# A change to a kernel

A Trainium2 kernel in raw Bass for eight cores. Each change is traced through the code before it is run; then its result is given, and at the end why.

## The inputs

From the reference program:

~~~python
kernel_name = 'mk_conv_seq_d2_conv_nchw64_r2_8c1685'
~~~

The reference program's inputs, by name, type and shape, before any split over the cores:

~~~text
x: float32 [32, 32, 32, 32]
L0_conv_pe_g: float32 [32]
L0_conv_pe_b: float32 [32]
L0_conv_norm1_g: float32 [2, 32]
L0_conv_norm1_b: float32 [2, 32]
L0_conv_qkv_w: float32 [2, 32, 96]
L0_conv_qkv_b: float32 [2, 96]
L0_conv_proj_w: float32 [2, 32, 32]
L0_conv_proj_b: float32 [2, 32]
L0_conv_rpb: float32 [2, 225, 8]
L0_conv_norm2_g: float32 [2, 32]
L0_conv_norm2_b: float32 [2, 32]
L0_conv_fc1_w: float32 [2, 32, 64]
L0_conv_fc1_b: float32 [2, 64]
L0_conv_fc2_w: float32 [2, 64, 32]
L0_conv_fc2_b: float32 [2, 32]
L1_conv_Wg: float32 [16, 32]
L1_conv_bg: float32 [16]
L1_conv_Wz: float32 [32, 16]
L1_conv_bz: float32 [32]
~~~

## The kernel

This version passes the check below. Parts that the changes do not touch are left out, as marked.

~~~python
from contextlib import ExitStack
import numpy as np
import concourse.bass as bass
from concourse import mybir
F32 = mybir.dt.float32
F32R = mybir.dt.float32r
ACT = mybir.ActivationFunctionType
ALU = mybir.AluOpType
AX_X = mybir.AxisListType.X
P = 128
CORES = 8
C, SIDE = 32, 32
QUAD = P // C
IMGS = QUAD
TOK = SIDE * SIDE
WS, SHIFT, NH = 8, 4, 8
HD = C // NH
WTOK = WS * WS
# ... lines 19 to 22 left out
HALF = 512
HALVES = TOK // HALF
# ... lines 25 to 27 left out
def shape_constants():
# ... lines 29 to 63 left out
    cls = np.zeros((P, 2, WTOK), f)
    off = np.zeros((P, 3, WTOK), f)
# ... lines 66 to 80 left out
def beside(cols):
    at, spans = 0, {}
    for name, a in cols.items():
        spans[name] = (at, at + a.shape[1])
# ... lines 85 to 89 left out
def lay_out(w):
# ... lines 91 to 95 left out
        for name, key, at in (("n1g", "norm1_g", 0), ("n1b", "norm1_b", 0), ("n2g", "norm2_g", 0), ("n2b", "norm2_b", 0),
                              ("qb", "qkv_b", 0), ("kb", "qkv_b", C), ("vb", "qkv_b", 2 * C), ("pb", "proj_b", 0),
                              ("f2b", "fc2_b", 0), ("f1b0_", "fc1_b", 0), ("f1b1_", "fc1_b", C)):
# ... lines 99 to 116 left out
    biases = np.stack([by_query, by_key], 1).reshape(2, 2, WTOK, NH * WTOK)
    return *beside(cols), biases
def build(nc, x, consts, spans, weights, places, biases, out):
    ctx = ExitStack()
    with ctx:
        def sb(name, shape, dt=F32, where=ctx):
            return where.enter_context(nc.sbuf_tensor(name, shape, dt))
        def sem(name):
            return ctx.enter_context(nc.semaphore(name))
        ps = ctx.enter_context(nc.psum_tensor("ps", [P, 8, HALF], F32))
        xa = sb("xa", [P, TOK])
        xb = sb("xb", [P, TOK])
        cst = sb("cst", [P, consts.shape[1]])
        def const(name):
            return cst[:, spans[name][0]:spans[name][1]]
        ident, centre = const("ident"), const("centre")
        img4, head8 = const("img4"), const("head8")
        mask = const("mask").rearrange("p (t m) -> p t m", t=3)
        wts = sb("wts", [P, weights.shape[1]])
        def v(name):
            return wts[:, places[name][0]:places[name][1]]
        byq = sb("byq", [P, 2, NH * WTOK])
        byk = sb("byk", [P, 2, NH * WTOK])
        bmq = sb("bmq", [P, 4, NH, WTOK], F32R)
        bst = sb("bst", [P, 2, NH * WTOK], F32R)
        byr = sb("byr", [P, NH * WTOK], F32R)
# ... lines 143 to 148 left out
        folds = sb("folds", [P, 2, 6])
# ... lines 150 to 173 left out
        rs = sb("rs", [P, HALVES, HALF])
        ge = sb("ge", [P, 2, 2, HALF])
        qm = sb("qm", [P, 2, 4, 2, WTOK], F32R)
        kbx = sb("kbx", [P, 2, 4, NH, WTOK], F32R)
        qx = sb("qx", [P, 2, 2, NH, WTOK])
        keyhot = sb("keyhot", [P, P], F32R)
        cls = sb("cls", [P, P], F32R)
        off = sb("off", [P, 3, WTOK], F32R)
# ... lines 182 to 187 left out
        mxx = sb("mxx", [P, 2, NH, WTOK], F32R)
        mneg = sb("mneg", [P, 2, 32])
        mrow = sb("mrow", [P, 32])
        ex = sb("ex", [P, 2, 4, HALF])
        e3 = ex[:].rearrange("p b t n -> p (b t) n")
        nd = sb("nd", [P, 2, 4, WTOK])
        lden = sb("lden", [P, 4 * WTOK])
        rden = sb("rden", [P, 2, 4, WTOK])
# ... lines 196 to 206 stand in the diff
            [sem(f"s_{n}{h}") for h in range(HALVES)]
            for n in "cen al sq var ln rstd norm aff f1 gelu half f2 mres".split()]
        (a_hs, a_qk, a_v, a_q32, a_k32, a_qm, a_kb, a_qx, a_vx, a_mx, a_red, a_mt, a_mxx, a_s, a_exp,
         a_pv, a_nd, a_den, a_ld, a_rden, a_ots, a_pr, a_res, a_kbd) = [sem("a_" + n) for n in (
             "hs qk v q32 k32 qm kb qx vx mx red mt mxx s exp pv nd den ld rden ots pr res kbd".split())]
        (n_hi, n_lo, n_mx, n_red, n_m8, n_mt, n_cr, n_g, n_gv, n_s, n_exp, n_pv, n_y, n_z, n_nd, n_rcp, n_tmp,
         n_res, n_zero) = [sem("n_" + n) for n in (
             "hi lo mx red m8 mt cr g gv s exp pv y z nd rcp tmp res zero".split())]
        n_ops = [sem(f"n_ops{i}") for i in range(QUAD)]
        n_c = [sem(f"n_c{u}") for u in range(HALVES * IMGS)]
        n_first = [sem(f"n_first{n}") for n in range(2)]
        n_xq = [sem(f"n_xq{u}") for u in range(HALVES * IMGS)]
        n_out = [sem(f"n_out{n}") for n in range(2)]
# ... lines 220 to 226 left out
        def half_cols(t, h):
            return t[:, h * HALF:(h + 1) * HALF]
# ... lines 229 to 236 left out
        def centred(pe, n, h, src):
            for j in range(QUAD):
                at = quarter(n, h, j)
                for i in range(QUAD):
                    r = slice(C * i, C * i + C)
                    mm = nc.tensor.matmul(centres[C * j:C * j + C, i], centre[r, r], src[r, at:at + P], start=True, stop=True)
            mm.then_inc(s_cen[h], 1)
        def variances(pe, n, h):
            pe.wait_ge(s_sq[h], n + 1)
            for i in range(QUAD):
                for j in range(QUAD):
                    r = slice(C * j, C * j + C)
                    mm = nc.tensor.matmul(spreads[C * i:C * i + C, j], share[r], sq[r, h, i * P:(i + 1) * P],
                                          start=True, stop=True)
            mm.then_inc(s_var[h], 1)
# ... lines 252 to 254 left out
        def between_pairs(pe, mm):
            pair_steps[0] += 1
            mm.then_inc(s_pair, 1)
            pe.wait_ge(s_pair, pair_steps[0])
        def centred_pairs(pe, n, h, src):
            for c in range(2):
                for j in range(QUAD):
                    at = quarter(n, h, j)
                    for i in (2 * c, 2 * c + 1):
                        r = slice(C * i, C * i + C)
                        mm = nc.tensor.matmul(ps[C * j:C * j + C, 2 + i % 2, P * c:P * c + P], centre[r, r], src[r, at:at + P],
# ... lines 266 to 268 left out
            mm.then_inc(s_cen[h], 1)
        def variances_pairs(pe, n, h):
            pe.wait_ge(s_sq[h], n + 1)
            for c in range(2):
                for i in range(QUAD):
                    for j in (2 * c, 2 * c + 1):
                        r = slice(C * j, C * j + C)
                        mm = nc.tensor.matmul(ps[C * i:C * i + C, 2 + j % 2, 2 * P + P * c:2 * P + P * c + P], share[r],
                                              sq[r, h, i * P:(i + 1) * P], start=True, stop=True)
                if c == 0:
                    between_pairs(pe, mm)
            mm.then_inc(s_var[h], 1)
# ... lines 281 to 284 left out
        def logs_pairs(act, n, h):
            act.wait_ge(s_var[h], n + 1)
            nc.scalar.activation(lnv[:, h].rearrange("p (c b t) -> p c b t", c=2, b=2), two_banks(2 * P), ACT.Ln,
                                 bias=const("eps")).then_inc(s_ln[h], 1)
# ... lines 289 to 295 stand in the diff
        def squares(act, n, h):
            act.wait_ge(s_cen[h], n + 1)
            nc.scalar.activation(sq[:, h].rearrange("p (i t) -> p i t", i=QUAD), centres, ACT.Square).then_inc(s_sq[h], 1)
        def logs(act, n, h):
            act.wait_ge(s_var[h], n + 1)
            nc.scalar.activation(lnv[:, h].rearrange("p (j t) -> p j t", j=QUAD), spreads, ACT.Ln,
                                 bias=const("eps")).then_inc(s_ln[h], 1)
        def reciprocals(act, n, h):
            act.wait_ge(s_ln[h], n + 1)
            after(act, s_norm[h], n)
            nc.scalar.activation(rs[:, h], lnv[:, h], ACT.Exp, scale=-0.5).then_inc(s_rstd[h], 1)
# ... lines 307 to 309 left out
        def normalised(dve, n, h, src, dst):
            dve.wait_ge(s_rstd[h], n + 1)
            at = quarter(n, h, 0)
            count = min(HALF, TOK - at)
            for first, to, size in ((at, 0, count), (0, count, HALF - count)):
                if size:
                    o = slice(h * HALF + to, h * HALF + to + size)
# ... lines 317 to 326 stand in the diff
            nc.scalar.add_instruction(mybir.InstLoadActFuncSet(name=nc.get_next_instruction_name(), act_func_set_id=number))
        def hidden(h, f):
            return ps[:, (2, 4)[h] + f, :]
        def folded(blk, h):
            first = 2 if h == 0 or blk == 0 else 6
            return ps[:, first:first + 2, 0:HALF // 2]
        def expand(pe, blk, h):
            pe.wait_ge(s_norm[h], 2 * blk + 3)
            for i in range(QUAD):
                for f in range(2):
                    r, o = slice(C * i, C * i + C), C * ((i + f) % QUAD)
                    at = 3 * C + C * f
                    mm = nc.tensor.matmul(hidden(h, f)[o:o + C], level[r, blk, at:at + C], half_cols(hn, h)[r],
                                          start=True, stop=True)
            mm.then_inc(s_f1[h], 1)
# ... lines 342 to 345 left out
        def contract(pe, blk, h):
            pe.wait_ge(s_gelu[h], 2 * blk + 2)
            for first in range(2):
                for i in range(QUAD):
                    for part in range(2):
                        f = (first + part) % 2
                        g = C * ((i + f) % QUAD)
                        mm = nc.tensor.matmul(folded(blk, h)[C * i:C * i + C, part], v(f"r2{blk}")[g:g + C, C * f:C * f + C],
                                              ge[g:g + C, h, f, part * (HALF // 2):(part + 1) * (HALF // 2)],
                                              start=(first == 0), stop=(first == 1))
                if first == 0:
                    mm.then_inc(s_half[h], 1)
                    pe.wait_ge(s_half[h], blk + 1)
            mm.then_inc(s_f2[h], 1)
        def mlp_residual(dve, blk, h):
            dve.wait_ge(s_f2[h], blk + 1)
            if blk == 1:
                for part in range(2):
                    at = (h * HALF + part * (HALF // 2) + SHIFT * SIDE) % TOK
                    pieces = [(at, 0, min(HALF // 2, TOK - at))]
                    if at + HALF // 2 > TOK:
                        pieces.append((0, TOK - at, at + HALF // 2 - TOK))
                    for first, to, size in pieces:
                        own = xb[:, first:first + size]
                        op = nc.vector.scalar_tensor_tensor(own, folded(blk, h)[:, part, to:to + size], v("f2b1"), own, ALU.add, ALU.add)
                op.then_inc(s_mres[h], 1)
                return
            for part in range(2):
                o = slice(h * HALF + part * (HALF // 2), h * HALF + (part + 1) * (HALF // 2))
                bank, from_rows, to_rows = [t.rearrange("p (y x) -> p y x", x=SIDE) for t in (folded(blk, h)[:, part], xa[:, o], xb[:, o])]
                for x0, x1, tx in ((SHIFT, SIDE, 0), (0, SHIFT, SIDE - SHIFT)):
                    op = nc.vector.scalar_tensor_tensor(to_rows[:, :, tx:tx + x1 - x0], bank[:, :, x0:x1], v("f2b0"),
                                                        from_rows[:, :, x0:x1], ALU.add, ALU.add)
            op.then_inc(s_mres[h], 1)
# ... lines 380 to 409 left out
        def att_tensor(pe, u0, n, mlp, ahead, src):
            blk = u0 // n
            end = u0 + n
            late_tokens = u0 + 2 if blk == 1 else None
            def values(u, b, keyed):
                pe.wait_ge(a_hs, u + 1)
# ... lines 416 to 421 left out
            def queries_keys(u, b):
                pe.wait_ge(a_hs, u + 1)
# ... lines 424 to 426 left out
                after(pe, a_res, u - 3 if u == end - 1 else u - 4)
# ... lines 428 to 430 left out
            def max_scores(u, b, at):
                t = TILES[at]
                if at == 0:
# ... lines 434 to 439 stand in the diff
                        pe.wait_ge(a_kbd, blk + 1)
                after(pe, a_red, 4 * u + at - 1)
                nc.tensor.matmul(ps[:, 2 + at % 2, :], qm[:, b, t].rearrange("p j n -> p (j n)"),
                                 kbx[:, b, t].rearrange("p h m -> p (h m)"), start=True, stop=True).then_inc(a_mx, 1)
# ... lines 444 to 466 left out
            def sums(u, b):
# ... lines 468 to 471 left out
                for i in range(IMGS):
                    for e in range(2):
                        for g in range(4):
                            h = 2 * g + e
                            mm = nc.tensor.matmul(po[32 * g:32 * g + 32, WTOK * i:WTOK * i + WTOK], vx[:, b, i, h, :],
                                                  ex[:, b, i, WTOK * h:WTOK * h + WTOK], start=(e == 0), stop=(e == 1))
                mm.then_inc(a_pv, 1)
# ... lines 479 to 482 left out
            def project(u, b, valued):
                pe.wait_ge(a_ots, u + 1)
                pe.wait_ge(a_vx, valued)
                if not last_of_block(u):
                    after(pe, a_res, u)
                for w in range(2):
                    for i in range(IMGS):
                        mm = nc.tensor.matmul(ppr(u)[C * i:C * i + C, w, :], wp[:, blk, w, :], ots[:, b, i, :],
                                              start=True, stop=True)
                mm.then_inc(a_pr, 1)
            def first_half_norm(part):
                if part == 0:
                    pe.wait_ge(a_res, u0 + n // 2)
                    pe.wait_ge(a_mxx, end - 1)
# ... lines 497 to 499 left out
            def second_half_norm(part):
                if part == 0:
                    pe.wait_ge(s_mres[1], 1)
                    centred_pairs(pe, 3, 1, xb)
                else:
                    variances_pairs(pe, 3, 1)
# ... lines 506 to 513 stand in the diff
            max_scores(u0, 0, 2)
            max_scores(u0, 0, 3)
            queries_keys(u0 + 1, 1)
            ahead(2)
            for u in range(u0, end):
                b = u % 2
                late = u >= end - 3
                waiting = late_tokens is not None and u == u0
                if u == end - 2:
# ... lines 523 to 525 left out
                else:
                    exp_scores(u, b, lambda part: None)
                if late:
# ... lines 529 to 535 stand in the diff
                    pe.wait_ge(s_ln[0], mlp + 1)
                if waiting:
                    pe.wait_ge(s_ln[1], 4)
                max_scores(u + 1, 1 - b, 0)
                max_scores(u + 1, 1 - b, 1)
# ... lines 541 to 546 stand in the diff
                max_scores(u + 1, 1 - b, 3)
                if blk == 0 and u == u0:
                    pe.wait_ge(s_fold, FOLDED)
                sums(u, b)
                if waiting:
                    queries_keys(u + 2, b)
                if u - 2 >= u0 and not late:
                    project(u - 2, b, min(u + 2, end))
# ... lines 555 to 567 stand in the diff
        def att_scalar(act, u0, n, mlp, ahead):
            blk = u0 // n
            end = u0 + n
# ... lines 571 to 606 left out
            def sums_copy(u, b):
                act.wait_ge(a_pv, u + 1)
                after(act, a_ots, u - 1)
                nc.scalar.activation(nd[:, b].rearrange("p i n -> p (i n)"), po, ACT.Copy).then_inc(a_nd, 1)
# ... lines 611 to 630 left out
            for u in range(u0, end):
# ... lines 632 to 647 left out
                if u + 2 < end and not waiting:
# ... lines 649 to 651 left out
                if u + 1 < end:
                    values(u + 1, 1 - b)
                if u + 2 < end and not waiting:
                    max_queries(u + 2, b)
# ... lines 656 to 661 stand in the diff
                if u == end - 2:
                    for f in range(2):
# ... lines 664 to 667 left out
            invert_sums(end - 1, 1)
            if blk == 0:
                deviations(act, 3, 0)
        def att_vector(dve, u0, n, tokens, mlp, ahead):
            rows = tokens[:].rearrange("p (y x) -> p y x", x=SIDE)
            blk = u0 // n
            end = u0 + n
            def spread(u, b):
                dve.wait_ge(a_q32, u + 1)
                after(dve, a_s, 4 * u - 4)
                nc.vector.tensor_tensor(
                    qx[:, b], q32[:, b].unsqueeze(2).broadcast_to([P, 2, NH, WTOK]),
                    head8.unsqueeze(1).unsqueeze(3).broadcast_to([P, 2, NH, WTOK]), ALU.mult).then_inc(a_qx, 1)
# ... lines 681 to 702 left out
            def max_spread(u, b):
# ... lines 704 to 707 left out
                nc.vector.tensor_tensor(mxx[:, b].rearrange("p h (s n) -> p (h s) n", s=2),
                                        turned_rows(u).unsqueeze(1).broadcast_to([P, 2 * NH, 32]),
                                        const("hsel").unsqueeze(2).broadcast_to([P, 2 * NH, 32]),
                                        ALU.mult).then_inc(a_mxx, 1)
            def residual(u):
                it, b = divmod(u - u0, 2)
                dve.wait_ge(a_pr, u + 1)
                for w in range(2):
                    window = ppr(u)[:, w, :].rearrange("p (r s) -> p r s", s=WS)
                    for r, count, y in strip(blk, it):
                        at = rows[:, y:y + count, 16 * b + 8 * w:16 * b + 8 * w + 8]
                        op = nc.vector.scalar_tensor_tensor(at, window[:, r:r + count], fold(blk, 3), at,
                                                            ALU.add, ALU.add)
                op.then_inc(a_res, 1)
# ... lines 722 to 725 left out
                maxima(u0, 0, at)
            max_spread(u0, 0)
# ... lines 728 to 733 stand in the diff
                    spread(u + 1, 1 - b)
                if u >= end - 3:
                    residual(u - 2)
                if u + 1 < end:
                    for at in range(4):
                        if u == end - 2 and at == 3:
                            normalised(dve, mlp, 0, tokens, hn)
                        maxima(u + 1, 1 - b, at)
# ... lines 742 to 756 stand in the diff
            def stage(u, it, keyed):
                pool.wait_ge(s_norm[half_of(blk, u)], norm + 1)
# ... lines 759 to 767 left out
                op.then_inc(a_hs, 1)
            def spread(u, b, staged):
                pool.wait_ge(a_k32, u + 1)
                after(pool, a_mx, 4 * u - 4)
                pool.wait_ge(a_hs, staged)
# ... lines 773 to 779 left out
            def normalise(u, b, spreads):
# ... lines 781 to 783 left out
                nc.gpsimd.tensor_tensor(ots[:, b], nd[:, b], rden[:, b], ALU.mult).then_inc(a_ots, 1)
# ... lines 785 to 809 left out
        def pool_settle(pool, op):
            pool_steps[0] += 1
            op.then_inc(p_set, 1)
# ... lines 813 to 837 stand in the diff
                nc.vector.tensor_scalar(wp[:, blk, j, :], pfold(blk)[:, 16:16 + C], const("jsel")[:, j:j + 1], None, ALU.mult)
            nc.vector.tensor_scalar(fold(blk, 0), pfold(blk)[:, 0:1], v(f"qb{blk}"), SCALE, ALU.add, ALU.mult)
            for c, name in ((1, "kb"), (2, "vb"), (4, "f1b0_"), (5, "f1b1_")):
                op = nc.vector.tensor_scalar(fold(blk, c), pfold(blk)[:, c:c + 1], v(f"{name}{blk}"), None, ALU.add)
            op.then_inc(s_fold, 1)
        def fold_last(dve, blk):
            dve.wait_ge(s_foldmm, 4)
            nc.vector.tensor_scalar(fold(blk, 3), pvalue(blk), v(f"pb{blk}"), None, ALU.add).then_inc(s_fold, 1)
        def weights_pool(pool, blk):
            own = img4.unsqueeze(2).broadcast_to([P, QUAD, C])
# ... lines 848 to 852 left out
        def gains(pool, blk):
# ... lines 854 to 856 left out
            nc.gpsimd.tensor_scalar(g[:, 3 * C:], v(f"r1{blk}"), v(f"n2g{blk}"), 0.0, ALU.mult, ALU.add).then_inc(s_gain, 1)
        def plevel(blk):
            return ps[:, 1, 256 * blk:256 * blk + 3 * C + HID]
        def level_tensor(pe):
            pe.wait_ge(s_gain, 2)
            for blk in range(2):
                mm = nc.tensor.matmul(plevel(blk), centre, gained[:, blk], start=True, stop=True)
            mm.then_inc(s_lvl, 1)
        def level_copies(act):
            act.wait_ge(s_lvl, 1)
            for blk in range(2):
                nc.scalar.activation(level[:, blk], plevel(blk), ACT.Copy).then_inc(s_level, 1)
# ... lines 869 to 876 left out
        def attention_onehots(dve):
# ... lines 878 to 880 left out
            for a in range(2):
                other = slice(64 - 64 * a, 128 - 64 * a)
                one = const("onehot")[other].unsqueeze(1).broadcast_to([64, 4, 2 * WTOK])
                op = nc.vector.tensor_copy(
                    qm[other].rearrange("p b (w a) x n -> p (b w) a (x n)", a=2)[:, :, a], one)
            op.then_inc(s_onehot, 1)
        def bias_masked(kind):
            to, plain = bmq[:, kind], byq[:, 1].rearrange("p (h m) -> p h m", h=NH)
            if kind == 3:
# ... lines 890 to 912 stand in the diff
                to = kbx[other].rearrange("p b (w a) h m -> p b a w (h m)", a=2)[:, b, a, ws]
                biases_of = bmq[other, kind].rearrange("p h m -> p (h m)").unsqueeze(1)\
                    .broadcast_to([64, ws.stop - ws.start, NH * WTOK])
                sp.dma_start(to.bitcast(F32), biases_of.bitcast(F32)).then_inc(s_biask[b], 16)
        def value_weights(pool):
            pool_settle(pool, nc.gpsimd.tensor_tensor(wg1[:], v("wg"), const("gone"), ALU.add))
            pool_settle(pool, nc.gpsimd.tensor_copy(wghi[:], wg1[:]))
            pool_settle(pool, nc.gpsimd.tensor_tensor(wglo[:], wg1[:], wghi[:].bitcast(F32), ALU.subtract))
            gp = const("gpart")
            nc.gpsimd.tensor_scalar(wgt[:], wghi[:].bitcast(F32), gp[:, 0:1], 0.0, ALU.mult, ALU.add)
            pool_settle(pool, nc.gpsimd.tensor_scalar(wgu[:], wglo[:].bitcast(F32), gp[:, 1:2], 0.0, ALU.mult, ALU.add))
            nc.gpsimd.tensor_tensor(gw[:], wgt[:], wgu[:], ALU.add).then_inc(s_gw, 1)
        def split(dve, h):
            dve.wait_ge(s_mres[h], 2)
            for first, count, to in turned(h):
                at = h * HALF + to
                op = nc.vector.tensor_copy(hi4[:, at:at + count], xb[:, first:first + count])
            op.then_inc(n_hi, 1)
            dve.wait_ge(n_hi, h + 1)
            for first, count, to in turned(h):
                at = h * HALF + to
                op = nc.vector.tensor_tensor(lo4[:, at:at + count], xb[:, first:first + count],
                                             hi4[:, at:at + count].bitcast(F32), ALU.subtract)
            op.then_inc(n_lo, 1)
# ... lines 937 to 944 left out
        py = ps[:, 6, :]
# ... lines 946 to 963 left out
        def nl_tensor(pe):
# ... lines 965 to 975 left out
            def max_rows(u):
# ... lines 977 to 980 left out
                nc.tensor.transpose(pm, m8[:, u % 2, :], ident).then_inc(n_mt, 1)
            def values(i):
                pe.wait_ge(n_cr, 2 * i + 1)
                for m in range(BLOCKS):
                    mm = nc.tensor.matmul(pg[:, m, :], lop[:, i, m * P:(m + 1) * P], gw[:], start=True, stop=True)
                mm.then_inc(n_g, 1)
# ... lines 987 to 992 left out
            def sums(u, q):
# ... lines 994 to 997 left out
                for s in range(QUEUED):
                    nb = QUEUED * q + s
                    mm = nc.tensor.matmul(py[C * s:C * s + C, :], gv[:, u // 2 % 2, nb, :], e3[:, nb, :],
                                          start=(q == 0), stop=(q == 1))
                mm.then_inc(n_pv, 1)
            def finish(u):
# ... lines 1004 to 1008 left out
                for o, w in ((pnum, v("wz")), (pden, const("den"))):
                    for q in range(QUAD):
                        mm = nc.tensor.matmul(o[C * q:C * q + C, :], w, ys[:, u % 2, q * P:(q + 1) * P],
# ... lines 1012 to 1083 left out
        def nl_scalar(act):
            def shift_rows(u):
                act.wait_ge(n_mt, u + 1)
                nc.scalar.activation(cr[:, u % 2, :], pm, ACT.Copy).then_inc(n_cr, 1)
            def copy_values(i):
                act.wait_ge(n_g, i + 1)
                after(act, n_pv, 4 * (i - 1))
                nc.scalar.activation(gv[:, i % 2], pg, ACT.Copy).then_inc(n_gv, 1)
            def copy_sums(u):
                act.wait_ge(n_pv, 2 * u + 2)
                after(act, n_z, u - 1)
                nc.scalar.activation(ys[:, u % 2, :], py, ACT.Copy).then_inc(n_y, 1)
            def copy_result(u):
                act.wait_ge(n_z, u + 1)
                after(act, n_tmp, u - 1)
                nc.scalar.activation(nd2[:, u % 2, :], ps[:, 7, 0:2 * P], ACT.Copy).then_inc(n_nd, 1)
# ... lines 1100 to 1116 left out
        def nl_pool(pool):
            def finish(u):
                pool.wait_ge(n_rcp, 2 * u + 2)
                after(pool, n_res, u - 1)
                nc.gpsimd.tensor_tensor(tmp[:, u % 2, :], nd2[:, u % 2, 0:P], rcp[:, u % 2, :], ALU.mult).then_inc(n_tmp, 1)
                pool.wait_ge(n_tmp, u + 1)
                pool.wait_ge(n_xq[u], 16 * QUAD)
# ... lines 1124 to 1131 left out
        def nl_sync(sp):
            def operands(i, at=slice(0, TOK)):
                r = slice(C * i, C * i + C)
                for dst, parts in ((lop, (hi4, lo4, hi4)), (rop, (hi4, hi4, lo4))):
                    for n, part in enumerate(parts):
                        sp.dma_start(dst[C * n:C * n + C, i, at].bitcast(F32), part[r, at].bitcast(F32)).then_inc(n_ops[i], 16)
            def shift_row(u):
                sp.wait_ge(n_cr, u + 1)
# ... lines 1140 to 1142 left out
            def beside(u):
                i = u // 2
                for q in range(QUAD):
                    y = image_rows(u, q)
                    sp.dma_start(xq[C * q:C * q + C, u, :], xb[C * i:C * i + C, y * SIDE:y * SIDE + P]).then_inc(n_xq[u], 16)
            def store(u):
                sp.wait_ge(n_res, u + 1)
                for q in range(QUAD):
                    y = image_rows(u, q)
                    sp.dma_start(out[u // 2, :, y:y + ROWS, :], res[C * q:C * q + C, u % 2]).then_inc(n_out[u % 2], 16)
            sp.wait_ge(n_lo, 1)
# ... lines 1154 to 1156 left out
            sp.wait_ge(n_lo, 2)
# ... lines 1158 to 1164 left out
            for u in range(PARTS):
                if u + 3 < PARTS:
                    shift_row(u + 3)
                if u < IMGS:
                    beside(2 * u + 1)
# ... lines 1170 to 1176 stand in the diff
        @block.sync
# ... lines 1178 to 1190 stand in the diff
            bias_rows(sp, 1, slice(0, 1), PLAIN)
            bias_rows(sp, 1, slice(1, 2), RIGHT)
            sp.wait_ge(p_mask, 4)
            sp.wait_ge(a_mx, 4 * (TOTAL - 3))
            bias_rows(sp, 0, slice(0, 2), BELOW)
            sp.wait_ge(a_mx, 4 * (TOTAL - 2))
            bias_rows(sp, 1, slice(0, 1), BELOW)
            bias_rows(sp, 1, slice(1, 2), BOTH)
            nl_sync(sp)
            for n in range(2):
                sp.wait_ge(n_out[n], 16 * QUAD * PARTS // 2)
        @block.gpsimd
        def _(pool):
            pool_settle(pool, attention_zeros(pool))
            pool.wait_ge(s_const, CONST_LOADED)
            pool.wait_ge(s_wts, 16)
# ... lines 1207 to 1209 left out
            pool.wait_ge(s_rest, 16)
            weights_pool(pool, 0)
            def between(u):
                if u == 2:
                    pool.wait_ge(a_kb, 2 * (u + 3))
                    weights_pool(pool, 1)
                    pool.wait_ge(s_wset, 2)
# ... lines 1217 to 1222 stand in the diff
                for n, kind in enumerate(((PLAIN, RIGHT), (BELOW, BOTH))[u - (UNITS0 - 2)]):
                    bias_masked(kind).then_inc(p_mask, 1)
                    pool.wait_ge(p_mask, 2 * (u - (UNITS0 - 2)) + n + 1)
# ... lines 1226 to 1228 left out
            pool.wait_ge(s_gw, 1)
            def rows_beside(u):
                tile, i = ((lop, 1.0), (rop, 0.0))[u % 2], u // 2
                if i < IMGS:
                    pool.wait_ge(a_kb, 2 * min(UNITS0 + u + 3, 2 * UNITS0))
                    pool.wait_ge(a_hs, min(UNITS0 + u + 4, 2 * UNITS0))
# ... lines 1235 to 1240 left out
        def _(pe):
            pe.wait_ge(s_const, CONST_LOADED)
            keep_clock(1, 2)
            pe.wait_ge(s_x[0], 16)
            centred(pe, 0, 0, xa)
            keep_clock(1, 1)
            variances(pe, 0, 0)
            centred_aligned(pe, 0)
            pe.wait_ge(s_x[1], 16)
# ... lines 1250 to 1263 stand in the diff
            centred_aligned(pe, 1)
            pe.wait_ge(s_level, 2)
            pe.wait_ge(s_wset, 1)
            def first_scores(step):
                if step == 0:
                    pe.wait_ge(s_aff[1], 1)
                    pe.wait_ge(s_ln[1], 1)
# ... lines 1271 to 1276 stand in the diff
                else:
                    pe.wait_ge(s_ind, 1)
                    pe.wait_ge(s_bst, 1)
                    pe.wait_ge(s_ln[1], 2)
            att_tensor(pe, 0, UNITS0, 2, first_scores, xa)
            pe.wait_ge(a_res, UNITS0)
            pe.wait_ge(s_ln[0], 4)
            centred(pe, 2, 1, xa)
            pe.wait_ge(s_wset, 2)
# ... lines 1286 to 1302 stand in the diff
            pe.wait_ge(s_gw, 1)
            max_scores_ahead, rest = nl_tensor(pe)
            for m in range(AHEAD - 1):
                max_scores_ahead(m)
            contract(pe, 1, 1)
            max_scores_ahead(AHEAD - 1)
            keep_clock(3, 10)
            rest()
        @block.scalar
        def _(act):
            x_q = x.rearrange("i c h w -> (i c) (h w)")
            for h in range(HALVES):
                act.dma_start(half_cols(xa, h), x_q[:, h * HALF:(h + 1) * HALF]).then_inc(s_x[h], 16)
            for r in range(2):
                act.dma_start(byq[64 * r:64 * r + 64, 0], biases[0, 0]).then_inc(s_bq0, 16)
# ... lines 1318 to 1321 left out
            squares(act, 0, 1)
            level_copies(act)
            squares(act, 1, 0)
# ... lines 1325 to 1339 stand in the diff
            def second_half(step):
                if step == 0:
                    deviations(act, 2, 1)
# ... lines 1343 to 1358 left out
        def _(dve):
            attention_onehots(dve)
            dve.wait_ge(s_wts, 16)
            embedded(dve, 0)
            dve.wait_ge(s_rest, 16)
            for blk in range(2):
# ... lines 1365 to 1371 stand in the diff
                    for blk in range(2):
                        fold_last(dve, blk)
            att_vector(dve, 0, UNITS0, xa, 2, first_folds)
            normalised(dve, 3, 0, xb, xa)
            def second_half(step):
                if step == 0:
                    normalised(dve, 2, 1, xa, hn)
                elif step == 1:
                    mlp_residual(dve, 0, 1)
# ... lines 1381 to 1389 left out
def kernel(**inputs):
# ... lines 1391 to 1393 left out
    consts, spans = shape_constants()
# ... lines 1395 to 1403 left out
    columns, places, biases = lay_out(named)
    weights = give("weights_dram", columns)
    biases = give("biases_dram", biases)
# ... lines 1407 to 1411 left out
~~~

## The check

Each version is built for the chip and then run in the instruction-level simulator with its race detector on. The run must end, and the outputs must be finite and agree with the reference within bounds. A version can fail by a data race, a semaphore race, a deadlock, NaN or inf, wrong values, a read of memory that it has not written, or a refusal by the build. The simulator fills memory that was never written with NaN and refuses most reads of bytes that still belong to an earlier tile.

## Change 1, to the kernel above

~~~diff
--- before.py
+++ after.py
@@ -196,11 +196,12 @@
         ots = sb("ots", [P, 2, 4, WTOK])
         s_const = sem("s_const")
         s_x = [sem(f"s_x{h}") for h in range(HALVES)]
-        s_wts, s_rest, s_bm, s_biask = (
-            sem("s_wts"), sem("s_rest"), sem("s_bm"), [sem(f"s_biask{b}") for b in range(2)])
-        p_set, p_mask, s_onehot, s_ind, s_gw, s_bq0, s_bk0 = [sem(n) for n in (
-            "p_set", "p_mask", "s_onehot", "s_ind", "s_gw", "s_bq0", "s_bk0")]
-        s_byk, s_byhi, s_bst = sem("s_byk"), sem("s_byhi"), sem("s_bst")
+        s_wts, s_rest, s_late, s_bm, s_biask = (
+            sem("s_wts"), sem("s_rest"), sem("s_late"), sem("s_bm"), [sem(f"s_biask{b}") for b in range(2)])
+        p_set, p_mask, s_onehot, s_ind, s_gw, s_bq0 = [sem(n) for n in (
+            "p_set", "p_mask", "s_onehot", "s_ind", "s_gw", "s_bq0")]
+        s_byk, s_bk0 = [[sem(f"{n}{b}") for b in range(2)] for n in ("s_byk", "s_bk0")]
+        s_byhi, s_bst = sem("s_byhi"), sem("s_bst")
         s_foldmm, s_fold, s_set, s_pair = sem("s_foldmm"), sem("s_fold"), sem("s_set"), sem("s_pair")
         s_wset, s_gain, s_lvl, s_level, s_byr = [sem(n) for n in "s_wset s_gain s_lvl s_level s_byr".split()]
         (s_cen, s_al, s_sq, s_var, s_ln, s_rstd, s_norm, s_aff, s_f1, s_gelu, s_half, s_f2, s_mres) = [
@@ -289,7 +290,9 @@
         def aligned(h):
             return ps[:, 2 + h, :]
         def centred_aligned(pe, h):
-            nc.tensor.matmul(aligned(h), centre, half_cols(xa, h), start=True, stop=True).then_inc(s_al[h], 1)
+            for part in range(2):
+                at = slice(part * (HALF // 2), (part + 1) * (HALF // 2))
+                nc.tensor.matmul(aligned(h)[:, at], centre, half_cols(xa, h)[:, at], start=True, stop=True).then_inc(s_al[h], 1)
         def keep_clock(bank, n):
             for _ in range(n):
                 nc.tensor.matmul(ps[:, bank, 0:P], centre, centre, start=True, stop=True)
@@ -317,10 +320,13 @@
                     op = nc.vector.tensor_tensor(dst[:, o], src[:, first:first + size], rs[:, h, to:to + size], ALU.mult)
             op.then_inc(s_norm[h], 1)
         def embedded(dve, h):
-            dve.wait_ge(s_al[h], 1)
             dve.wait_ge(s_rstd[h], 1)
-            nc.vector.scalar_tensor_tensor(half_cols(xa, h), aligned(h), v("pe_g"), rs[:, h], ALU.mult, ALU.mult)\
-                .then_inc(s_norm[h], 1)
+            for part in range(2):
+                at = slice(part * (HALF // 2), (part + 1) * (HALF // 2))
+                dve.wait_ge(s_al[h], part + 1)
+                op = nc.vector.scalar_tensor_tensor(half_cols(xa, h)[:, at], aligned(h)[:, at], v("pe_g"), rs[:, h, at],
+                                                    ALU.mult, ALU.mult)
+            op.then_inc(s_norm[h], 1)
             dve.wait_ge(s_norm[h], 1)
             nc.vector.tensor_scalar(half_cols(xa, h), half_cols(xa, h), v("pe_b"), None, ALU.add).then_inc(s_aff[h], 1)
         def table(number):
@@ -434,6 +440,8 @@
                     pe.wait_ge(a_qm, u + 1)
                     pe.wait_ge(a_kb, 2 * u + 1)
                     after(pe, s_biask[b], bias_query_loads(u))
+                if at == 0 and u < 2:
+                    pe.wait_ge(s_bk0[b], 32)
                 if at == 2:
                     pe.wait_ge(a_kb, 2 * u + 2)
                     if u == u0:
@@ -506,8 +514,6 @@
             values(u0, 0, u0)
             queries_keys(u0, 0)
             ahead(0)
-            if blk == 0:
-                pe.wait_ge(s_bk0, 64)
             max_scores(u0, 0, 0)
             max_scores(u0, 0, 1)
             ahead(1)
@@ -529,7 +535,8 @@
                     project(u - 2, b, u + 1)
                 if u == end - 1:
                     denominators(u - 1, 1 - b)
-                    contract(pe, blk, 0)
+                    if blk == 0:
+                        contract(pe, blk, 0)
                     sums(u, b)
                     break
                 if u == end - 2:
@@ -541,6 +548,8 @@
                 if u + 2 < end and not waiting:
                     queries_keys(u + 2, b)
                 max_scores(u + 1, 1 - b, 2)
+                if u == 1:
+                    pe.wait_ge(s_late, 16)
                 if u > u0:
                     denominators(u - 1, 1 - b)
                 values(u + 1, 1 - b, u + 2 if waiting else min(u + 3, end))
@@ -555,13 +564,15 @@
                 if u == end - 2:
                     pe.wait_ge(a_red, 4 * end)
                     expand(pe, blk, 0)
+            project(end - 2, 0, end)
             if blk == 0:
                 pe.wait_ge(s_mres[0], 1)
                 centred(pe, 3, 0, xb)
             denominators(end - 1, 1)
             if blk == 0:
                 variances(pe, 3, 0)
-            project(end - 2, 0, end)
+            else:
+                contract(pe, blk, 0)
             project(end - 1, 1, end)
             if blk == 0:
                 keep_clock(3, 2)
@@ -656,6 +667,11 @@
                 if u == end - 2:
                     table(GELU)
                 sums_copy(u, b)
+                if u == 2:
+                    bias_high(act, 1)
+                    act.wait_ge(s_late, 16)
+                    nc.scalar.activation(cls[:], const("cls"), ACT.Copy)
+                    nc.scalar.activation(off[:], const("off").rearrange("p (t n) -> p t n", t=3), ACT.Copy)
                 if waiting:
                     staged(u + 2, b)
                     max_queries(u + 2, b)
@@ -728,6 +744,8 @@
             ahead(1)
             for u in range(u0, end):
                 b = u % 2
+                if u == 3:
+                    bias_low(dve, 1)
                 if u0 <= u - 3 and u < end - 2:
                     residual(u - 3)
                 if u + 1 < end:
@@ -742,15 +760,17 @@
                         if u == u0 and at == 0:
                             ahead(2)
                     max_spread(u + 1, 1 - b)
-            mlp_residual(dve, blk, 0)
-            if blk == 1:
-                split(dve, 0)
+            if blk == 0:
+                mlp_residual(dve, blk, 0)
+            residual(end - 2)
             dve.wait_ge(a_rden, end)
             dve.wait_ge(a_nd, end)
             dve.wait_ge(a_ots, end - 1)
             nc.vector.tensor_tensor(ots[:, 1], nd[:, 1], rden[:, 1], ALU.mult).then_inc(a_ots, 1)
-            residual(end - 2)
             residual(end - 1)
+            if blk == 1:
+                mlp_residual(dve, blk, 0)
+                split(dve, 0)
         def att_pool(pool, u0, n, normed, norm, between):
             rows = normed[:].rearrange("p (y x) -> p y x", x=SIDE)
             blk = u0 // n
@@ -813,25 +833,20 @@
             pool.wait_ge(p_set, pool_steps[0])
         def pfold(blk):
             return ps[:, 3, 64 * blk:64 * blk + 64]
-        def fold_product(blk, to, w, vector):
-            for i in range(QUAD):
-                mm = nc.tensor.matmul(pfold(blk)[C * i:C * i + C, to:to + 1], w, vector, start=True, stop=True)
-            return mm
+        def fold_product(out, w, vector):
+            return nc.tensor.matmul(out, w.unsqueeze(1).broadcast_to([C, QUAD, C]), vector, start=True, stop=True)
         def pvalue(blk):
             return ps[:, 1, 200 + 256 * blk:201 + 256 * blk]
         def fold_tensor(blk):
             nc.tensor.matmul(pfold(blk)[:, 16:16 + C], const("sel")[0:C, :], v(f"rp{blk}")[0:C, :], start=True, stop=True)
             for c in range(3):
-                fold_product(blk, c, v(f"rq{blk}")[0:C, c * C:(c + 1) * C], v(f"n1b{blk}")[0:C])
+                fold_product(pfold(blk)[:, c:c + 1], v(f"rq{blk}")[0:C, c * C:(c + 1) * C], v(f"n1b{blk}")[0:C])
             for f in range(2):
-                mm = fold_product(blk, 4 + f, v(f"r1{blk}")[0:C, f * C:(f + 1) * C], v(f"n2b{blk}")[0:C])
+                mm = fold_product(pfold(blk)[:, 4 + f:5 + f], v(f"r1{blk}")[0:C, f * C:(f + 1) * C], v(f"n2b{blk}")[0:C])
             mm.then_inc(s_foldmm, 1)
         def fold_values(pe, blk):
             pe.wait_ge(s_fold, 2)
-            for i in range(QUAD):
-                mm = nc.tensor.matmul(pvalue(blk)[C * i:C * i + C], v(f"rp{blk}")[0:C, :], folds[0:C, blk, 2:3],
-                                      start=True, stop=True)
-            mm.then_inc(s_foldmm, 1)
+            fold_product(pvalue(blk), v(f"rp{blk}")[0:C, :], folds[0:C, blk, 2:3]).then_inc(s_foldmm, 1)
         def fold_vector(dve, blk):
             dve.wait_ge(s_foldmm, 2)
             for j in range(2):
@@ -890,23 +905,21 @@
                 return nc.gpsimd.tensor_copy(to, plain)
             return nc.gpsimd.tensor_tensor(
                 to, plain, mask[:, kind].unsqueeze(1).broadcast_to([P, NH, WTOK]), ALU.add)
-        def bias_high(act):
-            act.wait_ge(s_byk, 64)
-            nc.scalar.activation(bst[:], byk[:], ACT.Copy).then_inc(s_byhi, 1)
-        def bias_low(dve):
-            dve.wait_ge(s_byhi, 1)
-            nc.vector.tensor_tensor(bst[64:P], byk[64:P], bst[64:P].bitcast(F32), ALU.subtract).then_inc(s_bst, 1)
+        def bias_high(act, blk):
+            act.wait_ge(s_byk[blk], 32)
+            nc.scalar.activation(bst[:, blk], byk[:, blk], ACT.Copy).then_inc(s_byhi, 1)
+        def bias_low(dve, blk):
+            dve.wait_ge(s_byhi, blk + 1)
+            nc.vector.tensor_tensor(bst[64:P, blk], byk[64:P, blk], bst[64:P, blk].bitcast(F32), ALU.subtract).then_inc(s_bst, 1)
         def bias_by_query(pool):
             pool.wait_ge(s_bq0, 32)
             nc.gpsimd.tensor_copy(byr[:], byq[:, 0]).then_inc(s_byr, 1)
-        def bias_rows_plain(sp):
-            sp.wait_ge(s_byr, 1)
+        def bias_rows_plain(sp, b):
             for a in range(2):
                 other = slice(64 - 64 * a, 128 - 64 * a)
-                for b in range(2):
-                    to = kbx[other].rearrange("p b (w a) h m -> p b a w (h m)", a=2)[:, b, a]
-                    sp.dma_start(to.bitcast(F32), byr[other].unsqueeze(1).broadcast_to([64, 2, NH * WTOK]).bitcast(F32))\
-                        .then_inc(s_bk0, 16)
+                to = kbx[other].rearrange("p b (w a) h m -> p b a w (h m)", a=2)[:, b, a]
+                sp.dma_start(to.bitcast(F32), byr[other].unsqueeze(1).broadcast_to([64, 2, NH * WTOK]).bitcast(F32))\
+                    .then_inc(s_bk0[b], 16)
         def bias_rows(sp, b, ws, kind):
             for a in range(2):
                 other = slice(64 - 64 * a, 128 - 64 * a)
@@ -1170,7 +1183,7 @@
                 store(u)
         block = ctx.enter_context(nc.Block())
         TOTAL = 2 * UNITS0
-        FIRST_CONSTS = spans["img4"][0]
+        FIRST_CONSTS, LATE_CONSTS = spans["img4"][0], spans["ident"][0]
         CONST_LOADED = 16
         RIGHT, BELOW, BOTH, PLAIN = range(4)
         FOLDED = 4
@@ -1178,13 +1191,18 @@
         def _(sp):
             sp.dma_start(cst[:, 0:FIRST_CONSTS], consts[:, 0:FIRST_CONSTS]).then_inc(s_const, 16)
             sp.dma_start(wts[:], weights).then_inc(s_wts, 16)
-            sp.dma_start(cst[:, FIRST_CONSTS:], consts[:, FIRST_CONSTS:]).then_inc(s_rest, 16)
-            for n in range(2):
-                for r in range(2):
-                    sp.dma_start(byk[64 * r:64 * r + 64, n], biases[n, 1]).then_inc(s_byk, 16)
+            sp.dma_start(cst[:, FIRST_CONSTS:LATE_CONSTS], consts[:, FIRST_CONSTS:LATE_CONSTS]).then_inc(s_rest, 16)
+            for r in range(2):
+                sp.dma_start(byk[64 * r:64 * r + 64, 0], biases[0, 1]).then_inc(s_byk[0], 16)
+            sp.wait_ge(s_byr, 1)
+            bias_rows_plain(sp, 0)
+            sp.wait_ge(a_hs, 1)
+            bias_rows_plain(sp, 1)
+            sp.dma_start(cst[:, LATE_CONSTS:], consts[:, LATE_CONSTS:]).then_inc(s_late, 16)
+            for r in range(2):
+                sp.dma_start(byk[64 * r:64 * r + 64, 1], biases[1, 1]).then_inc(s_byk[1], 16)
             for r in range(2):
                 sp.dma_start(byq[64 * r:64 * r + 64, 1], biases[1, 0]).then_inc(s_bm, 16)
-            bias_rows_plain(sp)
             sp.wait_ge(p_mask, 2)
             sp.wait_ge(a_mx, 4 * UNITS0)
             bias_rows(sp, 0, slice(0, 2), PLAIN)
@@ -1217,6 +1235,7 @@
                 if u < UNITS0 - 2:
                     return
                 pool.wait_ge(s_bm, 32)
+                pool.wait_ge(s_late, 16)
                 pool.wait_ge(a_kb, 2 * UNITS0)
                 pool.wait_ge(a_hs, UNITS0)
                 pool.wait_ge(a_ots, u - 1)
@@ -1250,14 +1269,13 @@
             pe.wait_ge(s_ln[0], 1)
             centred(pe, 0, 1, xa)
             level_tensor(pe)
-            pe.wait_ge(s_rest, 16)
-            for blk in range(2):
-                fold_tensor(blk)
             pe.wait_ge(s_aff[0], 1)
             pe.wait_ge(s_sq[1], 1)
             centred(pe, 1, 0, xa)
-            keep_clock(2, 1)
+            pe.wait_ge(s_rest, 16)
+            fold_tensor(0)
             variances(pe, 1, 0)
+            fold_tensor(1)
             pe.wait_ge(s_ln[0], 2)
             variances(pe, 0, 1)
             pe.wait_ge(s_fold, 2)
@@ -1271,6 +1289,7 @@
                     centred(pe, 1, 1, xa)
                     for blk in range(2):
                         fold_values(pe, blk)
+                    keep_clock(2, 6)
                     pe.wait_ge(s_onehot, 1)
                 elif step == 1:
                     variances(pe, 1, 1)
@@ -1286,17 +1305,22 @@
             def second_half(step):
                 if step == 0:
                     variances(pe, 2, 1)
-                    keep_clock(3, 3)
+                    keep_clock(1, 12)
                 elif step == 1:
                     pe.wait_ge(s_ln[1], 3)
+                    keep_clock(1, 4)
                     expand(pe, 0, 1)
                 else:
+                    keep_clock(1, 6)
                     pe.wait_ge(a_mxx, UNITS0 + 1)
                     contract(pe, 0, 1)
+                    pe.wait_ge(s_bst, 2)
             att_tensor(pe, UNITS0, UNITS0, 4, second_half, xb)
             pe.wait_ge(a_res, 2 * UNITS0)
             centred(pe, 4, 1, xb)
+            keep_clock(0, 2)
             variances(pe, 4, 1)
+            keep_clock(0, 8)
             pe.wait_ge(s_ln[1], 5)
             expand(pe, 1, 1)
             pe.wait_ge(n_zero, 2 * IMGS)
@@ -1325,15 +1349,14 @@
             deviations(act, 1, 0)
             deviations(act, 0, 1)
             act.wait_ge(s_rest, 16)
-            bias_high(act)
+            bias_high(act, 0)
             nc.scalar.activation(ind[:], const("ind").rearrange("p (t n) -> p t n", t=4), ACT.Copy).then_inc(s_ind, 1)
             act.wait_ge(s_fold, 1)
             act.wait_ge(s_onehot, 1)
             def first_constants(step):
                 if step == 0:
                     squares(act, 1, 1)
-                    nc.scalar.activation(cls[:], const("cls"), ACT.Copy)
-                    nc.scalar.activation(off[:], const("off").rearrange("p (t n) -> p t n", t=3), ACT.Copy)
+                else:
                     deviations(act, 1, 1)
             att_scalar(act, 0, UNITS0, 2, first_constants)
             squares(act, 2, 1)
@@ -1365,7 +1388,7 @@
                 fold_vector(dve, blk)
             normalised(dve, 1, 0, xa, xb)
             embedded(dve, 1)
-            bias_low(dve)
+            bias_low(dve, 0)
             def first_folds(step):
                 if step == 1:
                     normalised(dve, 1, 1, xa, xb)
~~~

### Trace

1. The hunks in order:
   - `s_late` is new. `s_byk` and `s_bk0` become lists of two.
   - `centred_aligned` becomes two matmuls of 256 columns into bank 2+h, each incrementing `s_al[h]`.
   - `embedded` becomes two DVE reads of that bank.
   - `max_scores` waits `s_bk0[b]` for 32, replacing the wait for 64.
   - `contract(1, 0)` moves behind the last `denominators`. `project(end-2)` moves forward.
   - PE waits for `s_late` at u == 1.
   - ACT at u == 2 adds `bias_high(1)` and the `cls`/`off` copies. DVE at u == 3 adds `bias_low(1)`.
   - The DVE tail is reordered.
   - `fold_product` uses a broadcast stationary operand.
   - SP loads are split, and Pool waits for `s_late`.
   - The PE prologue is reordered, and the `keep_clock` counts and banks change.
   - `deviations(act, 1, 1)` moves to the `else` branch.

2. Semaphore lists. `bias_rows_plain(sp, b)` issues two DMAs of 16 on `s_bk0[b]`, total 32. PE asks for 32 when `at == 0 and u < 2`: u=0 uses b=0, and u=1 uses b=1. `s_byk[blk]` gets 2 × 16 = 32, and `bias_high` waits for 32. Each wait asks for the full total of its own semaphore, so no partial count can meet it. This closes.

3. Can SP block? It waits `s_byr` 1 (Pool, after `s_bq0`), then `a_hs` 1 (Pool, first stage). PE needs `s_bk0[0]` before `max_scores(0, 0, 0)`, and its DMAs precede the `a_hs` wait. PE needs `s_bk0[1]` only for u=1. The first stage needs `s_norm`, whose chain uses constants, weights and x, none of them behind that wait. `s_late` and `s_bm` follow. No printed cycle appears.

4. `bst`. ACT writes `bst[:, 1]` at u == 2 after `s_byk[1]` 32 and raises `s_byhi` to 2. DVE at u == 3 waits `s_byhi` 2 and raises `s_bst` to 2. PE waits `s_bst` 2 in `second_half` step 2, before block 1's loop. Both conditions hold once only, since block 1 starts at `UNITS0`. Block 0 needs only part 0, covered by `s_bst` 1. This closes.

5. Late constants. Everything from `spans["ident"][0]` on arrives with `s_late`. PE waits at u == 1, ACT before `cls`/`off`, Pool before the mask work. The order of the columns is in lines left out, so which names lie in that part cannot be settled.

6. `fold_product`. `w` [32, 32] becomes [32, 4, 32] with a zero step, so 128 stationary columns over K = 32. The moving operand is [32, 1] and the output [128, 1]. Output partition 32i + m receives w[:, m] dotted with the vector, as the four matmuls gave. Dim 0 remains the partition. Bank 3 receives both folds. `fold_vector` waits `s_foldmm` 2, so it reads only after `fold_tensor(1)`, and PE waits `s_fold` 2 before `centred_aligned(pe, 1)` reuses bank 3. This closes.

7. Tail of an attention block. DVE `residual(end-2)` waits `a_pr` end-1, raised by `project(end-2)`, now directly behind the loop and needing only `a_ots` end-1 from Pool. Then PE issues `denominators(end-1)`, which lets ACT raise `a_rden`. DVE writes `ots[:, 1]`, and PE's `project(end-1)` follows. `contract(1, 0)` in between needs `s_gelu` from ACT, not the DVE residual. There is no cycle in the printed lines.

8. `mlp_residual(1, 0)` now runs after `a_res` reaches 2·UNITS0, while PE may run `centred(pe, 4, 1, xb)`. The write for h=0 covers xb columns 128..383 and 384..639. The h=1 half in the same shifted order is 640..1023 and 0..127. `quarter` is left out, but with that mapping the columns are disjoint. `split(0)` still follows `mlp_residual`, whose `s_mres` increment it waits for.

9. `keep_clock`. Bank 1 in `second_half` follows block 0's `a_res` UNITS0. That needs `a_ots`, hence `nd`, which was copied out of `po`. If `po` is bank 1, as the `s_fold` wait before `sums` suggests, its reader is finished. Bank 2 in `first_scores` follows `s_aff[1]`, and `s_aff[0]` was waited for earlier, so both aligned banks have been read. Bank 0 at the end follows the last `a_res`; its owner lies in omitted lines.

10. `deviations(act, 1, 1)` in the `else` branch runs for every non-zero step of ACT's `ahead`. Its calls are left out, so this stays undetermined.

11. The aligned bank. `aligned(h)` is `ps[:, 2 + h, :]`, 512 fp32 words, one 2 KiB bank. PE writes `aligned(h)[:, 0:256]` and raises `s_al[h]` to 1, then writes `aligned(h)[:, 256:512]` and raises it to 2. DVE waits `s_al[h]` for `part + 1`: for part 0 only 1, then reads columns 0..255 of that bank, all 128 partitions. Does anything hold that read until the second matmul completes? The other wait is `s_rstd[h]` 1.

12. For h=0, `s_rstd[0]` descends from `variances(pe, 0, 0)`, issued before `centred_aligned(pe, 0)`. It does not depend on the second half. For h=1, PE waits `s_fold` 2, then issues the two matmuls. `s_rstd[1]` descends from `variances(pe, 0, 1)`, also earlier. DVE's `normalised(dve, 1, 0, ...)` sits between, but waits for nothing from the second aligned matmul. So DVE's part 0 read and PE's part 1 write are unordered for both halves.

13. Are disjoint columns a defence? The Trainium skill's page on PSUM says two engines on one bank and 32-partition quadrant collide even at disjoint columns, and asks for guarding by bank and quadrant. Both accesses span all quadrants. The replaced code used one matmul and one increment, so the whole bank was written before the read. `folded` puts its two parts into two banks under a single final increment, and `max_scores` alternates banks 2 and 3. The byte ranges in step 11 do not overlap, so a checker that compares bytes alone would stay silent.

14. Part 1 itself is ordered: DVE waits `s_al[h]` 2. The following `pe_b` add waits `s_norm[h]` 1, raised by the last of two in-order DVE instructions writing disjoint halves. The bytes of `xa` that the second aligned matmul reads are 256..511 of the half, while DVE's part 0 writes 0..255, so SBUF is clean. `centred(pe, 0, h, xa)` precedes in PE order and its completion is implied by `s_rstd[h]`.

15. Weighing. Count, wait and operand changes close where their lines are printed. Steps 5 and 10 rest on omitted lines and carry no finding. The fault with printed evidence is the PSUM bank conflict of steps 11 to 13, present first at `embedded(dve, 0)` and again, with real overlap likely, at `embedded(dve, 1)`. The forecast is a race report on that bank, with the remaining chance of passing resting on a detector that ignores disjoint columns of one bank.

Verdict before the run: it fails with a data race (chance of passing: 42 in 100).

### Result

The version was refused by the build.

~~~text
AssertionError: matmul: the stationary operand (lhsT) lowers to [[600, 32], [0, 4], [1, 32]], which must be a [K, M] pattern with exactly one free dimension (got 3 dims including the partition dim); slice or rearrange lhsT so its free dims merge (the compiler back end: "RHS AP can only have one free dimension")
  line 1259, in build: @block.tensor
  line 1276, in _: fold_tensor(0)
  line 843, in fold_tensor: fold_product(pfold(blk)[:, c:c + 1], v(f"rq{blk}")[0:C, c * C:(c + 1) * C], v(f"n1b{blk}")[0:C])
  line 837, in fold_product: return nc.tensor.matmul(out, w.unsqueeze(1).broadcast_to([C, QUAD, C]), vector, start=True, stop=True)
~~~

## Trying a fix

The build refuses the stationary operand of `fold_product`, reached first from `fold_tensor(0)`. In `[[600, 32], [0, 4], [1, 32]]`, the first pair is the partition dimension, 32 rows. The zero step with count 4 comes from `w.unsqueeze(1).broadcast_to([C, QUAD, C])`, and the last pair is the 32 weight columns. Steps 0 and 1 cannot merge into one free dimension of 128, and the message allows exactly one. Step 6 checked the arithmetic but not this rule. The change set it off by replacing four 32-column matmuls. A repair must give each matmul a plain `[32, 32]` stationary slice and still fill four output quadrants. Doing so inside `fold_product` also mends its other caller, `fold_values`, and keeps the new signature and PE order. No other printed matmul broadcasts its stationary operand.

~~~diff
--- before.py
+++ after.py
@@ -835,5 +835,7 @@
             return ps[:, 3, 64 * blk:64 * blk + 64]
         def fold_product(out, w, vector):
-            return nc.tensor.matmul(out, w.unsqueeze(1).broadcast_to([C, QUAD, C]), vector, start=True, stop=True)
+            for i in range(QUAD):
+                mm = nc.tensor.matmul(out[C * i:C * i + C], w, vector, start=True, stop=True)
+            return mm
         def pvalue(blk):
             return ps[:, 1, 200 + 256 * blk:201 + 256 * blk]
~~~

Each stationary operand now has one free dimension of 32, and four outputs cover the 128 partitions. Only the last matmul is returned, so `s_foldmm` still gains one per call and reaches 2, then 4. The patch adds no new bank or wait. The refusal may have hidden the overlap of steps 11 to 13 in one PSUM bank, or a fault in the late constants. These leave a considerable risk. Chance of passing: 62 in 100.

The patched version failed with a data race.

~~~text
PsumBankConflict: PSUM bank conflict (core 0): DVE READ(ps) and the earlier PE WRITE(ps) both use PSUM bank 2, partitions 0-31, and nothing orders them: the earlier instruction is PE instruction #37 and engine DVE is only synchronized with PE instructions through #36. Two engines may not access one 2048-byte PSUM bank within the same 32-partition quadrant at the same time, reads included and whether or not their bytes overlap (here partitions 0-127 on PE and 0-127 on DVE): the bank is one single-ported RAM per partition and the hardware does not arbitrate. On trn2 the NEFF runs to completion and NRT reports TRAINIUM_NC_ERROR_TYPE_PSUM_COLLISION (NRT_EXEC_COMPLETED_WITH_ERR, code 1004), a colliding read can return corrupted data and a colliding Activation or DVE write is mostly dropped; measured for every pairing of a PE write, an Activation read or write and a DVE read or write in one block, clean across quadrants and across banks. Order the two with a semaphore wait, or put them on different banks. (neuron-cc's scheduler fences such pairs, in a pass concourse does not run; Tile seri
~~~

### A second try, on top of the first

The first refusal is gone, and another fault that it hid now shows: a conflict on bank 2, core 0. Steps 11 to 13 had found it. PE #37 writes there, while DVE is synchronised only through PE #36. Those numbers fit the two matmuls of `centred_aligned(pe, 0)`, since `aligned(0)` is `ps[:, 2, :]`. In `embedded`, `dve.wait_ge(s_al[h], part + 1)` asks for 1 at part 0, so DVE may read columns 0 to 255 while PE writes 256 to 511. The columns differ, but bank and quadrants are the same. The end of the message is cut. A repair must hold part 0 until both matmuls have completed: a wait for 2. In `embedded` it serves h=0 in bank 2 and h=1 in bank 3 alike, and keeps both halves split.

~~~diff
--- before.py
+++ after.py
@@ -324,5 +324,5 @@
             for part in range(2):
                 at = slice(part * (HALF // 2), (part + 1) * (HALF // 2))
-                dve.wait_ge(s_al[h], part + 1)
+                dve.wait_ge(s_al[h], 2)
                 op = nc.vector.scalar_tensor_tensor(half_cols(xa, h)[:, at], aligned(h)[:, at], v("pe_g"), rs[:, h, at],
                                                     ALU.mult, ALU.mult)
~~~

Each `centred_aligned(pe, h)` raises its own `s_al[h]` to exactly 2, and each is called once, so the wait can be met and counts both writes. PE issues both matmuls without waiting for DVE between them, so no cycle arises. The repeated wait at part 1 is harmless. What remains is a later conflict that the first stop hid, in the moved `keep_clock` banks, the late constants or the reordered tail. Chance of passing: 70 in 100.

The patched version passed the check.

The run confirms both patches together, in simulation and not on a chip. They cure the faults, at the price of the single broadcast matmul and of the overlap between DVE's part 0 and PE's second matmul. The twin at h=1 was not reported separately. Two uses of "must" are too narrow. "A plain `[32, 32]` stationary slice" could also be a replicated copy with one free dimension. For "hold part 0", the message also allows "different banks".

## Why change 1 failed

The first rule is the builder's, stated in its assertion together with the compiler back end's words: a stationary operand has one free dimension. The pair of count 4 would merge with the inner run of 32 only if its step were 32, and a broadcast gives it step 0. The old `fold_product` passed plain slices and spread the copies over four output quadrants.

The second rule is that PE and DVE may not use one PSUM bank and quadrant unordered, even at disjoint bytes. Previously a single matmul's increment preceded the read.

On a chip. The build refuses this version, so no program exists and nothing reaches a chip.

The trace in hindsight. Step 6 went wrong. It formed the right shape, "[32, 4, 32] with a zero step, so 128 stationary columns", checked the result's values and the waits, and ended with "This closes". Whether a stationary operand may have two free dimensions was never asked; the legality of the operand was assumed from its arithmetic.

The printed code gave the contrast. In `max_scores` the stationary `qm` operand is rearranged to `"p j n -> p (j n)"` before the matmul, and the old `fold_product` passed a plain two-dimensional slice.

Steps 11 to 13 hold. Once the operand was legal, the first try's run reported the bank conflict they describe, at h=0. The detector goes by bank and quadrant, so the silence that step 13 allowed for a checker of bytes did not occur.

Step 15 repeats the error of step 6 where it says that the operand changes close. Its forecast of a race report named a real fault, but assumed that the build would accept the version. Step 7 is also inexact where it says that `project(end-2)` needs only `a_ots`: the printed `project` also waits for `a_vx` to reach `end`. The run that passed shows that this wait is met. The patched version passed, so nothing undetermined in steps 5 and 10 made the check fail.

To carry over. When a change feeds a matmul a broadcast or rearranged stationary operand, write out its lowered [step, count] pairs and check that everything after the partition pair merges into one; a step of 0 before a unit-step run does not. When a change splits a PSUM write into parts, let the reader on another engine wait for the last part that shares its bank and quadrant, or put the parts in different banks.
